# A change to a kernel

A Trainium2 kernel in Tile for eight cores. Each change is traced through the code before it is run; then its result is given, and at the end why.

## The inputs

From the reference program:

~~~python
kernel_name = 'mk_audio_tower_d1_tok_audfeat1024_r4_910d22'
~~~

The reference program's inputs, by name, type and shape, before any split over the cores:

~~~text
x: bfloat16 [32, 250, 256]
L0_tok_ln_gamma: bfloat16 [512]
L0_tok_ln_beta: bfloat16 [512]
L0_tok_W: bfloat16 [256, 512]
L0_tok_b: bfloat16 [256]
L0_attn_W_q: bfloat16 [256, 256]
L0_attn_W_k: bfloat16 [256, 256]
L0_attn_W_v: bfloat16 [256, 256]
L0_attn_b_q: bfloat16 [256]
L0_attn_b_k: bfloat16 [256]
L0_attn_b_v: bfloat16 [256]
L0_ffn_shared_up: bfloat16 [1024, 256]
L0_ffn_shared_gate: bfloat16 [1024, 256]
L0_ffn_shared_down: bfloat16 [256, 1024]
L0_ffn_routed_up: bfloat16 [7, 1024, 256]
L0_ffn_routed_gate: bfloat16 [7, 1024, 256]
L0_ffn_routed_down: bfloat16 [7, 256, 1024]
L0_ffn_router_w: bfloat16 [7, 256]
~~~

## The kernel

This version passes the check below.

~~~python
from concourse import bass, mybir
from concourse.dve_ops import TENSOR_TENSOR_REDUCE
from concourse.libnrt import PhysicalAddress, get_dma_mask_from_physical, logical_to_physical_core_id
from concourse.masks import make_identity
F32 = mybir.dt.float32
BF = mybir.dt.bfloat16
F16 = mybir.dt.float16
I32 = mybir.dt.int32
ACT = mybir.ActivationFunctionType
ALU = mybir.AluOpType
AX = mybir.AxisListType
CORES = ("core_a", "core_b", "hbm")
NB, T, D, FI, E, DFF = 4, 125, 256, 512, 7, 1024
TOK = NB * T
SL = 2 * TOK
GROUP = [list(range(8))]
GROUPS = [[7], [0, 1], [2, 3, 4], [5, 6]]
def input_shard_spec():
    return {
        "x": (CORES, None, None),
        "L0_ffn_shared_gate": (CORES, None),
        "L0_ffn_shared_up": (CORES, None),
        "L0_ffn_shared_down": (None, CORES),
        "L0_ffn_routed_gate": (None, CORES, None),
        "L0_ffn_routed_up": (None, CORES, None),
        "L0_ffn_routed_down": (None, None, CORES),
    }
def two(ap):
    return ap.rearrange("p (j t) -> p j t", j=2)
def kernel(tc, ins, outs):
    nc = tc.nc
    with (
        tc.sbuf_pool(name="const", bufs=1) as cp,
        tc.sbuf_pool(name="work", bufs=2) as wp,
        tc.psum_pool(name="psum", bufs=1) as pp,
    ):
        k = Kernel(tc, nc, ins, outs[0], cp, wp, pp)
        with tc.manual_schedule(engines={nc.tensor.engine, nc.scalar.engine, nc.vector.engine, nc.gpsimd.engine}):
            with tc.sbuf_pool(name="early", bufs=1) as ep:
                k.front(ep)
            with tc.sbuf_pool(name="late", bufs=1, reuse_waits="tile") as lp:
                k.ffn(lp)
class Kernel:
    def __init__(self, tc, nc, ins, out, cp, wp, pp):
        self.tc, self.nc, self.ins, self.out = tc, nc, ins, out
        self.cp, self.wp, self.pp = cp, wp, pp
    def bank(self, shape, dt, tag="g"):
        return self.pp.tile(shape, dt, name=tag, tag=tag, bufs=4 if tag == "g" else 2)
    def front(self, ep):
        nc, ins, cp, wp, tc = self.nc, self.ins, self.cp, self.wp, self.tc
        zero = ep.tile([128, 512], BF, name="zero")
        nc.vector.memset(zero[:], 0.0)
        xt = ep.tile([T, NB, FI], BF, name="xt")
        wtok = ep.tile([128, 2, FI], BF, name="wtok")
        xin = [ins["x"][b].rearrange("(t r) c -> t (r c)", r=2) for b in range(NB)]
        nc.scalar.preload_act_table_set("natural_log_exp_and_others")
        nc.scalar.dma_start(out=xt[:, 1, :], in_=xin[1])
        nc.scalar.dma_start(out=wtok[:], in_=ins["L0_tok_W"].rearrange("(k p) f -> p k f", p=128))
        for b in (0, 2, 3):
            nc.sync.dma_start(out=xt[:, b, :], in_=xin[b])
        gb = cp.tile([8, 128], BF, name="gb")
        rows = cp.tile([16, 128], BF, name="rows")
        nc.gpsimd.dma_start(out=gb[0:4, :], in_=ins["L0_tok_ln_gamma"].rearrange("(c p) -> c p", p=128))
        nc.gpsimd.dma_start(out=gb[4:8, :], in_=ins["L0_tok_ln_beta"].rearrange("(c p) -> c p", p=128))
        ident = self.ident = cp.tile([128, 128], BF, name="ident")
        make_identity(nc, ident[:])
        eps = cp.tile([128, 1], F32, name="eps")
        nc.gpsimd.memset(eps[:], 1e-5)
        ones = cp.tile([1, 128], BF, name="ones")
        nc.gpsimd.memset(ones[:], 1.0)
        btok = cp.tile([1, D], BF, name="btok")
        nc.gpsimd.dma_start(out=btok[:], in_=ins["L0_tok_b"].rearrange("(o d) -> o d", o=1))
        nc.gpsimd.dma_start(out=rows[0:2, :], in_=ins["L0_attn_b_q"].rearrange("(c p) -> c p", p=128))
        nc.gpsimd.dma_start(out=rows[2:16, :], in_=ins["L0_ffn_router_w"].rearrange("e (c p) -> (e c) p", p=128))
        bv = cp.tile([T, D], BF, name="bv")
        nc.gpsimd.dma_start(out=bv[:], in_=ins["L0_attn_b_v"].rearrange("(o d) -> o d", o=1).broadcast_to([T, D]))
        wq = ep.tile([128, 2, D], BF, name="wq")
        wk = ep.tile([128, 2, D], BF, name="wk")
        wv = ep.tile([128, 2, D], BF, name="wv")
        gn = ep.tile([128, 8, D], BF, name="gn")
        un = ep.tile([128, 8, D], BF, name="un")
        dn = ep.tile([128, 2, 8, 128], BF, name="dn")
        nc.sync.dma_start(out=gn[:, 7, :], in_=ins["L0_ffn_shared_gate"][:, :])
        nc.sync.dma_start(out=un[:, 7, :], in_=ins["L0_ffn_shared_up"][:, :])
        nc.sync.dma_start(out=dn[:, :, 7, :], in_=ins["L0_ffn_shared_down"].rearrange("(k p) f -> p k f", p=128))
        nc.sync.dma_start(out=wq[:], in_=ins["L0_attn_W_q"].rearrange("(k p) f -> p k f", p=128))
        nc.sync.dma_start(out=wk[:], in_=ins["L0_attn_W_k"].rearrange("(k p) f -> p k f", p=128))
        nc.sync.dma_start(out=wv[:], in_=ins["L0_attn_W_v"].rearrange("(k p) f -> p k f", p=128))
        for a, b in ((0, 2), (2, 7)):
            nc.sync.dma_start(out=gn[:, a:b, :], in_=ins["L0_ffn_routed_gate"][a:b].rearrange("e p h -> p e h"))
            nc.sync.dma_start(out=un[:, a:b, :], in_=ins["L0_ffn_routed_up"][a:b].rearrange("e p h -> p e h"))
            for k in range(2):
                nc.sync.dma_start(out=dn[:, k, a:b, :], in_=ins["L0_ffn_routed_down"][a:b, k * 128:(k + 1) * 128, :].rearrange("e p f -> p e f"))
        mine = self.mine = [ep.tile([128, len(g), 768], BF, name=f"mine{i}") for i, g in enumerate(GROUPS)]
        full = self.full = [cp.tile([128, 8, len(g), 768], BF, name=f"full{i}") for i, g in enumerate(GROUPS)]
        self.w = {e: full[i][:, :, j, :] for i, g in enumerate(GROUPS) for j, e in enumerate(g)}
        self.nw = 0
        def warm(n, tag=None):
            junk = self.bank([128, 512], F32) if tag else self.pp.tile([128, 512], F32, name="junk", tag=f"acc{self.nw % 2}")
            self.nw += not tag
            for _ in range(n):
                nc.tensor.matmul(junk[:], zero[:, 0:128], zero[:], start=True, stop=True)
        halves = []
        def wtrans(e):
            i, j = next((i, g.index(e)) for i, g in enumerate(GROUPS) if e in g)
            p = self.pp.tile([128, 768], BF, name="wt", tag=f"acc{self.nw % 2}")
            self.nw += 1
            for k in range(2):
                nc.tensor.transpose(p[:, k * 128:(k + 1) * 128], gn[:, e, k * 128:(k + 1) * 128], ident[:])
            for k in range(2):
                nc.tensor.transpose(p[:, 256 + k * 128:256 + (k + 1) * 128], un[:, e, k * 128:(k + 1) * 128], ident[:])
            for k in range(2):
                nc.tensor.transpose(p[:, 512 + k * 128:512 + (k + 1) * 128], dn[:, k, e, :], ident[:])
            for h in range(2):
                halves.append(lambda copy, h=h: copy(mine[i][:, j, h * 384:(h + 1) * 384], p[:, h * 384:(h + 1) * 384]))
        def evac(n=1, copy=nc.scalar.copy):
            for _ in range(n):
                halves.pop(0)(copy)
        def stats(src, mv, j, name):
            st = wp.tile([T, 6], F32, name=name + "st")
            nc.vector.bn_stats(st[:], src)
            return lambda: nc.vector.bn_aggr(mv[:, j, :], st[:])
        def rsqrt(mv, name):
            n = mv.shape[1]
            r = wp.tile([T, n], F32, name=f"{name}rs{n}")
            nc.scalar.activation(r[:], mv[:, :, 1], ACT.Ln, bias=eps[0:T, :])
            nc.scalar.activation(r[:], r[:], ACT.Exp, scale=-0.5)
            return r
        def normalise(dst, src, mv, r, j):
            nc.vector.tensor_scalar(dst, src, mv[:, j, 0:1], r[:, j:j + 1], ALU.subtract, ALU.mult)
        h1 = self.h2 = cp.tile([T, NB, D], F32, name="h1")
        hnT = ep.tile([128, 2, TOK], BF, name="hnT")
        xn = [ep.tile([T, 2, FI], BF, name=f"xn{g}") for g in range(2)]
        hn = [x[:, :, 0:D] for x in xn]
        xnT = [ep.tile([128, 4, 2, T], BF, name=f"xnT{g}") for g in range(2)]
        mv1 = [wp.tile([T, 2, 2], F32, name=f"mv1{g}") for g in range(2)]
        mv2 = [wp.tile([T, 2, 2], F32, name=f"mv2{g}") for g in range(2)]
        mv3 = [wp.tile([T, 2, 2], F32, name=f"mv3{g}") for g in range(2)]
        wtT = ep.tile([128, 4, D], BF, name="wtT")
        wtg = ep.tile([128, 4, D], BF, name="wtg")
        colf = cp.tile([128, 4], F32, name="colf")
        colb = cp.tile([128, 4], BF, name="colb")
        brow = cp.tile([1, D], BF, name="brow")
        S = [slice(2 * g * T, (2 * g + 2) * T) for g in range(2)]
        B2 = [slice(2 * g, 2 * g + 2) for g in range(2)]
        def x_transpose(g, j):
            p = self.bank([128, 4, T + 1], BF)
            for c in range(4):
                nc.tensor.transpose(p[:, c, 0:T], xn[g][:, j, c * 128:(c + 1) * 128], ident[0:T, 0:T])
            return lambda: (nc.scalar.copy if j else nc.vector.tensor_copy)(xnT[g][:, :, j, :], p[:, :, 0:T])
        def project(g, j):
            q = self.bank([T, D], F32)
            for c in range(4):
                nc.tensor.matmul(q[:], xnT[g][:, c, j, :], wtg[:, c, :], start=(c == 0), stop=False)
            def finish():
                nc.tensor.matmul(q[:], ones[:, 0:T], brow[:], start=False, stop=True)
                nc.scalar.activation(h1[:, 2 * g + j, :], q[:], ACT.Relu)
            return finish
        def hn_transpose(g):
            p = self.bank([128, 2, 2, T + 1], BF)
            for c in range(2):
                for j in range(2):
                    nc.tensor.transpose(p[:, c, j, 0:T], hn[g][:, j, c * 128:(c + 1) * 128], ident[0:T, 0:T])
            nc.vector.tensor_copy(hnT[:, :, S[g]].rearrange("p c (j t) -> p c j t", j=2), p[:, :, :, 0:T])
        qT = ep.tile([128, 2, TOK], BF, name="qT")
        kT = ep.tile([128, 2, TOK], BF, name="kT")
        bqs = cp.tile([128, 2], BF, name="bqs")
        rwt = cp.tile([128, 14], BF, name="rwt")
        self.rw = rwt[:].rearrange("p (e c) -> p c e", c=2)
        vt = ep.tile([T, NB, D], BF, name="vt")
        pe = ep.tile([T, NB, T], BF, name="pe")
        peT = ep.tile([T, NB, T], BF, name="peT")
        nmax = cp.tile([T, NB], F32, name="nmax")
        rinv = cp.tile([T, NB], F32, name="rinv")
        onec = cp.tile([128, 1], BF, name="onec")
        nc.gpsimd.memset(onec[:], 1.0)
        hn3 = self.hn3 = cp.tile([T, NB, D], F16, name="hn3")
        hn3T = self.hn3T = cp.tile([128, 2, TOK], BF, name="hn3T")
        ident16 = self.ident16 = cp.tile([128, 128], F16, name="ident16")
        nc.gpsimd.tensor_copy(ident16[:], ident[:])
        def qk(g):
            pk = self.bank([128, 2, 2 * T], F32)
            pq = self.bank([128, 2, 2 * T], F32)
            for p, w in ((pk, wk), (pq, wq)):
                for m in range(2):
                    for k in range(2):
                        nc.tensor.matmul(p[:, m, :], w[:, k, m * 128:(m + 1) * 128], hnT[:, k, S[g]], start=(k == 0), stop=(k == 1))
            nc.scalar.copy(kT[:, :, S[g]], pk[:])
            return lambda: nc.vector.tensor_scalar(qT[:, :, S[g]], pq[:], 0.0625, None, ALU.mult)
        def values(g):
            p = self.bank([T, 2, D], F32, "m")
            for j in range(2):
                b = 2 * g + j
                for k in range(2):
                    nc.tensor.matmul(p[:, j, :], hnT[:, k, b * T:(b + 1) * T], wv[:, k, :], start=(k == 0), stop=(k == 1))
            return lambda: nc.scalar.copy(vt[:, B2[g], :], p[:])
        def scores(g):
            sp = self.bank([T, 2, T], F32)
            for j in range(2):
                b = 2 * g + j
                kb = slice(b * T, (b + 1) * T)
                for k in range(2):
                    nc.tensor.matmul(sp[:, j, :], bqs[:, k:k + 1].broadcast_to([128, T]), kT[:, k, kb], start=(k == 0), stop=False)
                for k in range(2):
                    nc.tensor.matmul(sp[:, j, :], qT[:, k, kb], kT[:, k, kb], start=False, stop=(k == 1))
            return sp
        def rowmax(g, sp):
            nc.vector.tensor_reduce(nmax[:, B2[g]], sp[:], axis=AX.X, op=ALU.max, negate=True)
            for j in range(2):
                b = 2 * g + j
                nc.scalar.activation(pe[:, b, :], sp[:, j, :], ACT.Exp, bias=nmax[:, b:b + 1])
        def probs(g):
            p = self.bank([T, 2, T + 1], BF)
            for j in range(2):
                nc.tensor.transpose(p[:, j, 0:T], pe[:, 2 * g + j, :], ident[0:T, 0:T])
            nc.vector.tensor_copy(peT[:, B2[g], :], p[:, :, 0:T])
        def attend(g):
            z = self.bank([T, 2], F32, "m")
            p = self.bank([T, 2, D], F32)
            for j in range(2):
                nc.tensor.matmul(z[:, j:j + 1], peT[:, 2 * g + j, :], onec[0:T, :], start=True, stop=True)
            for j in range(2):
                b = 2 * g + j
                nc.tensor.matmul(p[:, j, :], peT[:, b, :], vt[:, b, :], start=True, stop=True)
            def add(j):
                b = 2 * g + j
                nc.vector.scalar_tensor_tensor(h1[:, b, :], p[:, j, :], rinv[:, b:b + 1], h1[:, b, :], ALU.mult, ALU.add)
            return lambda: nc.vector.reciprocal(rinv[:, B2[g]], z[:]), add
        def stats3(g):
            fs = [stats(h1[:, 2 * g + j, :], mv3[g], j, "c") for j in range(2)]
            for f in fs:
                f()
            return rsqrt(mv3[g], "c")
        def ln3(g, r):
            for j in range(2):
                b = 2 * g + j
                normalise(hn3[:, b, :], h1[:, b, :], mv3[g], r, j)
        def hn3_transpose(g):
            p = self.bank([128, 2, 2, T + 1], F16)
            for j in range(2):
                for c in range(2):
                    nc.tensor.transpose(p[:, c, j, 0:T], hn3[:, 2 * g + j, c * 128:(c + 1) * 128], ident16[0:T, 0:T])
            (nc.vector.tensor_copy if g else nc.scalar.copy)(hn3T[:, :, S[g]].rearrange("p c (j t) -> p c j t", j=2), p[:, :, :, 0:T])
        gather = tc.collective(replica_groups=GROUP, shared_outs=[f[:] for f in full], sems=len(GROUPS))
        cc = gather.__enter__()
        def send(i):
            cc.remote_dma_broadcast_einops(full[i][:], mine[i][:], remote_sem=cc.sems[i], repeat="R p e f -> S p R e f")
        warm(7)
        rp = self.bank([128, 8], BF, "m")
        nc.tensor.transpose(rp[:], gb[:], ident[0:8, 0:8])
        warm(1)
        def norm1(b, r):
            normalise(xn[b // 2][:, b % 2, :], xt[:, b, :], mv1[b // 2], r, b % 2)
        def stats1(b):
            return stats(xt[:, b, :], mv1[b // 2], b % 2, "a")
        def stats2(b):
            return stats(h1[:, b, :], mv2[b // 2], b % 2, "b")
        def scaled(c):
            nc.scalar.activation(wtg[:, c, :], pw[c // 2][:, c % 2, :], ACT.Copy, scale=colf[:, c:c + 1])
        a0 = stats1(0)
        a1 = stats1(1)
        a0()
        a1()
        r = rsqrt(mv1[0], "a")
        nc.vector.tensor_copy(colf[:], rp[:, 0:4])
        a0 = stats1(2)
        pw = []
        for h in range(2):
            p = self.pp.tile([128, 2, D], BF, name="pw", tag=f"acc{self.nw % 2}")
            self.nw += 1
            for c in range(2):
                for k in range(2):
                    nc.tensor.transpose(p[:, c, k * 128:(k + 1) * 128], wtok[:, k, (2 * h + c) * 128:(2 * h + c + 1) * 128], ident[:])
            pw.append(p)
        norm1(0, r)
        norm1(1, r)
        t0 = x_transpose(0, 0)
        t1 = x_transpose(0, 1)
        warm(3, "g")
        a1 = stats1(3)
        for c in range(4):
            scaled(c)
        t0()
        a0()
        a1()
        t1()
        r = rsqrt(mv1[1], "a")
        nc.vector.tensor_copy(colb[:], rp[:, 4:8])
        for h in range(2):
            nc.vector.tensor_copy(wtT[:, 2 * h:2 * h + 2, :], pw[h][:])
        q0 = project(0, 0)
        q1 = project(0, 1)
        bp = self.bank([1, D], F32, "m")
        nc.tensor.matmul(bp[:], ones[:, 0:1], btok[:], start=True, stop=False)
        for c in range(4):
            nc.tensor.matmul(bp[:], colb[:, c:c + 1], wtT[:, c, :], start=False, stop=(c == 3))
        nc.scalar.copy(brow[:], bp[:])
        norm1(2, r)
        norm1(3, r)
        t2 = x_transpose(1, 0)
        q0()
        q1()
        t3 = x_transpose(1, 1)
        t2()
        t3()
        a0 = stats2(0)
        a1 = stats2(1)
        a0()
        a1()
        r = rsqrt(mv2[0], "b")
        q2 = project(1, 0)
        q2()
        q3 = project(1, 1)
        q3()
        wtrans(7)
        warm(1, "g")
        for j in range(2):
            normalise(hn[0][:, j, :], h1[:, j, :], mv2[0], r, j)
        a0 = stats2(2)
        rp = self.bank([128, 16], BF, "m")
        nc.tensor.transpose(rp[:], rows[:], ident[0:16, 0:16])
        hn_transpose(0)
        evac(2)
        send(0)
        a1 = stats2(3)
        a0()
        a1()
        nc.vector.tensor_scalar(bqs[:], rp[:, 0:2], 0.0625, None, ALU.mult)
        nc.vector.tensor_copy(rwt[:], rp[:, 2:16])
        r = rsqrt(mv2[1], "b")
        for j in range(2):
            normalise(hn[1][:, j, :], h1[:, 2 + j, :], mv2[1], r, j)
        q0 = qk(0)
        q0()
        v0 = values(0)
        hn_transpose(1)
        v0()
        wtrans(0)
        wtrans(1)
        evac(1)
        for b in range(NB):
            nc.gpsimd.tensor_add(h1[:, b, :], h1[:, b, :], bv[:])
        self.constants()
        sp0 = scores(0)
        rowmax(0, sp0)
        q1 = qk(1)
        q1()
        v1 = values(1)
        v1()
        evac(1)
        probs(0)
        sp1 = scores(1)
        rowmax(1, sp1)
        evac(2)
        send(1)
        recip, add = attend(0)
        wtrans(2)
        recip()
        add(0)
        probs(1)
        add(1)
        recip, add = attend(1)
        wtrans(3)
        evac(2)
        recip()
        r0 = stats3(0)
        add(0)
        add(1)
        wtrans(4)
        warm(3, "g")
        evac(1)
        r1 = stats3(1)
        evac(1)
        ln3(0, r0)
        hn3_transpose(0)
        wtrans(5)
        ln3(1, r1)
        evac(2)
        nc.scalar.preload_act_table_set("silu_and_others")
        hn3_transpose(1)
        self.router()
        wtrans(6)
        evac(4, nc.vector.tensor_copy)
        send(2)
        send(3)
        for i in range(len(GROUPS)):
            cc.wait_inc(cc.sems[i], 16, acquire=[full[i][:]])
        gather.__exit__(None, None, None)
    def router(self):
        nc, cp = self.nc, self.cp
        lp = self.bank([T, NB, E], F32, "m")
        for b in range(NB):
            for k in range(2):
                nc.tensor.matmul(lp[:, b, :], self.hn3T[:, k, b * T:(b + 1) * T], self.rw[:, k, :], start=(k == 0), stop=(k == 1))
        iot = cp.tile([T, 2, NB, E], F32, name="iot")
        nc.gpsimd.iota(iot[:], pattern=[[0, 2], [0, NB], [1, E]], base=0, channel_multiplier=0, allow_small_or_imprecise_dtypes=True)
        lg = cp.tile([T, NB, 8], F32, name="lg")
        nc.gpsimd.memset(lg[:, :, E:], -3.0e38)
        nc.vector.tensor_copy(lg[:, :, 0:E], lp[:])
        mx = cp.tile([T, NB, 8], F32, name="mx")
        ix = cp.tile([T, NB, 8], mybir.dt.uint32, name="ix")
        for b in range(NB):
            nc.vector.max(mx[:, b, :], lg[:, b, :])
        for b in range(NB):
            nc.vector.max_index(ix[:, b, :], mx[:, b, :], lg[:, b, :])
        top = ix[:, :, 0:2].rearrange("p b i -> p i b").unsqueeze(3).broadcast_to([T, 2, NB, E])
        oh = self.oh = cp.tile([T, 2, NB, E], F32, name="oh")
        lt = cp.tile([T, 2, NB, E], F32, name="lt")
        mk = self.mk = cp.tile([T, NB, E], BF, name="mk")
        cm = self.cm = cp.tile([T, NB, E], BF, name="cm")
        nc.vector.tensor_tensor(oh[:], iot[:], top, ALU.is_equal)
        nc.vector.tensor_tensor(lt[:], iot[:], top, ALU.is_gt)
        nc.vector.tensor_tensor(mk[:], oh[:, 0], oh[:, 1], ALU.add)
        nc.vector.tensor_tensor(cm[:], lt[:, 0], lt[:, 1], ALU.add)
        ld = self.ld = cp.tile([T, NB, E], F32, name="ld")
        nc.vector.tensor_tensor(ld[:], lg[:, :, 0:E], mx[:, :, 0:1].broadcast_to([T, NB, E]), ALU.subtract)
        self.th = cp.tile([T, NB, E], F32, name="th")
    def slots_pe(self):
        nc = self.nc
        mk, cm = self.mk, self.cm
        sl = self.sl = self.bank([T, NB, E], F32, "m")
        nc.tensor.matmul(sl[:], self.upper[0:T, 0:T], mk[:], start=True, stop=False)
        for b in range(3):
            nc.tensor.matmul(sl[:, b + 1:, :], self.allone[0:T, 0:T], mk[:, b:b + 1, :].broadcast_to([T, 3 - b, E]), start=False, stop=False, skip_group_check=True)
        for b in range(NB):
            nc.tensor.matmul(sl[:], self.allone[0:T, 0:T], cm[:, b:b + 1, :].broadcast_to([T, NB, E]), start=False, stop=(b == 3))
        cn = self.cn = self.bank([T, 2, E], F32, "m")
        for i, src in enumerate((mk, cm)):
            for b in range(NB):
                nc.tensor.matmul(cn[:, i, :], self.allone[0:T, 0:T], src[:, b, :], start=(b == 0), stop=(b == 3))
    def constants(self):
        nc, cp = self.nc, self.cp
        allone = self.allone = cp.tile([128, 128], BF, name="allone")
        nc.gpsimd.memset(allone[:], 1.0)
        upper = self.upper = cp.tile([128, 128], BF, name="upper")
        nc.gpsimd.affine_select(upper[:], allone[:], pattern=[[1, 128]], compare_op=ALU.is_gt, fill=0.0, base=0, channel_multiplier=-1)
        slots16 = self.slots16 = cp.tile([T, SL], F16, name="slots16")
        nc.gpsimd.iota(slots16[:], pattern=[[1, SL]], base=0, channel_multiplier=0, allow_small_or_imprecise_dtypes=True)
        slotid = self.slotid = cp.tile([T, 8], F32, name="slotid")
        nc.gpsimd.iota(slotid[:], pattern=[[T, 8]], base=0, channel_multiplier=1, allow_small_or_imprecise_dtypes=True)
        xg = self.xg = cp.tile([128, 2, SL + TOK], BF, name="xg")
        nc.gpsimd.memset(xg[:, :, SL:], 0.0)
        yt = self.yt = [cp.tile([128, 2, TOK], BF, name=f"yt{i}") for i in range(2)]
        for t in yt:
            nc.gpsimd.memset(t[:], 0.0)
    def ffn(self, lp):
        tc, nc, cp, wp, pp = self.tc, self.nc, self.cp, self.wp, self.pp
        slots16, slotid, xg, yt = self.slots16, self.slotid, self.xg, self.yt
        acc = [pp.tile([T, 2, D], F32, name=f"acc{g}", tag=f"acc{g}") for g in range(2)]
        P = cp.tile([T, NB, SL], F16, name="P")
        s12 = cp.tile([T, 2, NB], F32, name="s12")
        cnt = cp.tile([1, 2, 8], I32, name="cnt")
        rng = cp.tile([T, 2, E], F32, name="rng")
        hbufs = [cp.tile([128, 8, TOK], BF, name="hs0"), lp.tile([128, 8, TOK], BF, name="hs1")]
        def slots_dve():
            nc.vector.memset(cnt[:], 1)
            tmp = cp.tile([T, 2, NB, E], F32, name="tmp")
            nc.vector.tensor_tensor(tmp[:], self.oh[:], self.sl[:].unsqueeze(1).broadcast_to([T, 2, NB, E]), ALU.mult)
            nc.vector.reduce_sum(s12[:], tmp[:], axis=AX.X)
            nc.vector.tensor_scalar(cnt[:, 0, 0:E], self.cn[0:1, 0, :], 1.0, None, ALU.max)
            nc.vector.tensor_copy(cnt[:, 1, 0:E], self.cn[0:1, 1, :])
            nc.vector.tensor_copy(rng[:, 0, :], self.cn[:, 1, :])
            nc.vector.tensor_tensor(rng[:, 1, :], self.cn[:, 0, :], rng[:, 0, :], ALU.add)
        pq = [wp.tile([T, TOK], F16, name=f"pq{i}", bufs=1) for i in range(2)]
        def build_p(h, b):
            c = slice(h * TOK, (h + 1) * TOK)
            q = pq[b % 2]
            nc.vector.tensor_scalar(q[:], slots16[:, c], s12[:, 0, b:b + 1], None, ALU.is_equal)
            nc.vector.tensor_scalar(P[:, b, c], slots16[:, c], s12[:, 1, b:b + 1], None, ALU.is_equal)
            if b % 2:
                for x in (b - 1, b):
                    nc.vector.tensor_tensor(P[:, x, c], P[:, x, c], pq[x % 2][:], ALU.add)
        def dispatch(h):
            for d in range(2):
                p = next_bank([128, TOK], F32) if h else self.bank([128, TOK], F32, "m")
                for b in range(NB):
                    nc.tensor.matmul(p[:], self.hn3[:, b, d * 128:(d + 1) * 128], P[:, b, h * TOK:(h + 1) * TOK], start=(b == 0), stop=(b == 3))
                nc.scalar.copy(xg[:, d, h * TOK:(h + 1) * TOK], p[:])
        ring = []
        def next_bank(shape, dt):
            ring.append(0)
            i = (len(ring) + 1) % 6
            return self.bank(shape, dt) if len(ring) <= 10 or i < 4 or self.last else pp.tile(shape, dt, name="ga", tag=f"acc{i - 4}")
        self.last = False
        w = self.w[7]
        hs = hbufs[0]
        def sgate(r):
            g = self.bank([128, TOK], F32)
            u = self.bank([128, TOK], F32)
            for k in range(2):
                nc.tensor.matmul(g[:], w[:, r, k * 128:(k + 1) * 128], self.hn3T[:, k, :], start=(k == 0), stop=(k == 1))
            for k in range(2):
                nc.tensor.matmul(u[:], w[:, r, 256 + k * 128:256 + (k + 1) * 128], self.hn3T[:, k, :], start=(k == 0), stop=(k == 1))
            s = wp.tile([128, TOK], BF, name="s")
            v = wp.tile([128, TOK], BF, name="v")
            nc.scalar.activation(s[:], g[:], ACT.Silu)
            nc.scalar.copy(v[:], u[:])
            nc.vector.tensor_tensor(hs[:, r, :], s[:], v[:], ALU.mult)
        def sdown(r):
            for b in range(NB):
                nc.tensor.matmul(acc[b // 2][:, b % 2, :], hs[:, r, b * T:(b + 1) * T], w[:, r, 512:768],
                                 start=(r == 0 and b % 2 == 0), stop=(r == 7), skip_group_check=True)
        why = "counts and offsets of a 500-token top-2 dispatch, clamped to at least 1 when written"
        def load_regs(eng, row, lo, hi):
            return nc.values_load_multi_w_load_instructions(
                cnt[0:1, row, :], engines=[eng.engine], min_val=lo, max_val=hi, skip_runtime_bounds_check_because=why)[1]
        def widths(eng):
            ns = load_regs(eng, 0, 1, TOK)
            for i in range(0, 8, 4):
                eng.move_shape([eng.shape_register(e) for e in range(i, i + 4)], [[(1, ns[e]), (1, 1), (1, 1), (1, 1)] for e in range(i, i + 4)])
        xes, hss, ms = {}, {}, {}
        def fetch(e):
            xes[e] = wp.tile([128, 2, TOK], BF, name="xe")
            if e == 0:
                nc.vector.tensor_copy(xes[e][:], xg[:, :, 0:TOK])
            else:
                nc.gpsimd.tensor_copy(xes[e][:], xg[:, :, bass.ds(offp[e], TOK)])
        pieces = [(h, b) for h in range(2) for b in range(NB)]
        for r in range(8):
            if r == 7:
                build_p(*pieces.pop(0))
                fetch(0)
                build_p(*pieces.pop(0))
            sgate(r)
            if r == 0:
                nc.scalar.activation(self.th[:], self.ld[:], ACT.Tanh, scale=0.5)
            if r == 1:
                self.slots_pe()
                slots_dve()
            if 1 <= r < 7:
                build_p(*pieces.pop(0))
            if r == 3:
                widths(nc.tensor)
            if r == 4:
                widths(nc.scalar)
            if r == 5:
                widths(nc.vector)
                offv = load_regs(nc.vector, 1, 0, SL)
                offp = load_regs(nc.gpsimd, 1, 0, SL)
            if r == 6:
                dispatch(0)
            if r >= 2:
                sdown(r - 2)
        def dyn(eng, e, ap):
            return ap.shape_from_register(eng.shape_register(e))
        iw = cp.tile([T, 2, 2 * (T + E)], F16, name="iw")
        for q in range(2):
            for c in (0, T + 2 * E):
                nc.gpsimd.tensor_copy(iw[:, q, c:c + T], self.ident16[0:T, 0:T])
        W = iw[:, :, T:T + 2 * E].rearrange("t q (j e) -> t q j e", j=2)
        ws = cp.tile([T, 8], F32, name="ws")
        em = cp.tile([T, 8, E], F32, name="em")
        sw = cp.tile([T, 8, 2, E], F32, name="sw")
        def weight_ops():
            v = nc.vector
            ex = cp.tile([T, NB, E], F32, name="ex")
            den = cp.tile([T, NB, E], F32, name="den")
            zs = cp.tile([T, NB], F32, name="zs")
            ts = cp.tile([T, NB], F32, name="ts")
            em2 = cp.tile([T, 8, E], F32, name="em2")
            sid = slotid[:].unsqueeze(2).broadcast_to([T, 8, E])
            return [
                lambda: v.tensor_scalar(den[:], self.th[:], -1.0, 1.0, ALU.mult, ALU.add),
                lambda: v.reciprocal(den[:], den[:]),
                lambda: v.scalar_tensor_tensor(ex[:], self.th[:], 1.0, den[:], ALU.add, ALU.mult),
                lambda: v.reduce_sum(zs[:], ex[:], axis=AX.X),
                lambda: v.tensor_tensor(ex[:], ex[:], self.mk[:], ALU.mult),
                lambda: v.reduce_sum(ts[:], ex[:], axis=AX.X),
                lambda: v.scalar_tensor_tensor(ts[:], zs[:], 1e-9, ts[:], ALU.mult, ALU.add),
                lambda: v.reciprocal(ts[:], ts[:]),
                lambda: v.tensor_tensor(W, ex[:].rearrange("t (q j) e -> t q j e", j=2), ts[:].rearrange("t (q j) -> t q j", j=2).unsqueeze(3).broadcast_to([T, 2, 2, E]), ALU.mult),
                lambda: v.tensor_tensor(em[:], sid, rng[:, 0:1, :].broadcast_to([T, 8, E]), ALU.is_ge),
                lambda: v.tensor_tensor(em2[:], sid, rng[:, 1:2, :].broadcast_to([T, 8, E]), ALU.is_lt),
                lambda: v.tensor_tensor(em[:], em[:], em2[:], ALU.mult),
            ]
        later = []
        def then(n, op):
            later.append([n, op])
        def run_later():
            for x in [x for x in later if x[0] == 0]:
                x[1]()
            later[:] = [[n - 1, op] for n, op in later if n]
        def block(s):
            for q in range(2):
                p = next_bank([T, 2 * (T + E)], F32)
                for j in range(2):
                    c = slice(j * T, j * T + T + E)
                    ci = slice(j * (T + E), (j + 1) * (T + E))
                    nc.tensor.matmul(p[:, c], P[:, 2 * q + j, s * T:(s + 1) * T], iw[:, q, ci], start=(j == 0), stop=(j == 1), skip_group_check=True)
                def out(p=p, q=q):
                    src = p[:].rearrange("t (j c) -> t j c", j=2)[:, :, 0:T]
                    dst = cs[:, s, 2 * q * T:(2 * q + 2) * T].rearrange("t (j c) -> t j c", j=2)
                    (nc.vector.tensor_copy if q else nc.scalar.copy)(dst, src)
                    nc.vector.tensor_tensor(sw[:, s, q, :], p[:, T:T + E], em[:, s, :], ALU.mult)
                then(0, out)
            if s == 7:
                then(2, lambda: nc.vector.reduce_sum(ws[:], sw[:].rearrange("t s q e -> t s (q e)"), axis=AX.X))
        ya = lp.tile([128, 2, SL + TOK], BF, name="ya")
        ys = lp.tile([T, 8, D], BF, name="ys")
        cs = lp.tile([T, 8, TOK], BF, name="cs")
        def rgate(e, r):
            pe = lambda ap: dyn(nc.tensor, e, ap)
            w, x = self.w[e], xes[e]
            if r == 0:
                hss[e] = hbufs[(e + 1) % 2]
            g = next_bank([128, TOK], F32)
            u = next_bank([128, TOK], F32)
            for k in range(2):
                nc.tensor.matmul(pe(g[:]), w[:, r, k * 128:(k + 1) * 128], pe(x[:, k, :]), start=(k == 0), stop=(k == 1))
            for k in range(2):
                nc.tensor.matmul(pe(u[:]), w[:, r, 256 + k * 128:256 + (k + 1) * 128], pe(x[:, k, :]), start=(k == 0), stop=(k == 1))
            s = wp.tile([128, TOK], BF, name="s")
            nc.scalar.activation(dyn(nc.scalar, e, s[:]), dyn(nc.scalar, e, g[:]), ACT.Silu)
            dv = lambda ap: dyn(nc.vector, e, ap)
            nc.vector.custom_op(TENSOR_TENSOR_REDUCE, out=dv(hss[e][:, r, :]), in0=dv(u[:]), in1=dv(s[:]), s0=0.0, s1=1.0)
        def rdown(e, r):
            pe = lambda ap: dyn(nc.tensor, e, ap)
            w = self.w[e]
            if r == 0:
                ms[e] = [self.bank([128, TOK], F32, "m") for c in range(2)]
            for c in range(2):
                nc.tensor.matmul(pe(ms[e][c][:]), w[:, r, 512 + c * 128:512 + (c + 1) * 128], pe(hss[e][:, r, :]), start=(r == 0), stop=(r == 7))
            if r == 7:
                y = yt[e % 2]
                for c in range(2):
                    if c and e == E - 1:
                        nc.vector.tensor_copy(dyn(nc.vector, e, y[:, c, :]), dyn(nc.vector, e, ms[e][c][:]))
                    else:
                        nc.scalar.activation(dyn(nc.scalar, e, y[:, c, :]), dyn(nc.scalar, e, ms[e][c][:]), ACT.Copy)
                if e >= E - 2:
                    then(0, lambda: nc.vector.tensor_copy(ya[:, :, bass.ds(offv[e], TOK)], y[:]))
                else:
                    nc.gpsimd.tensor_copy(ya[:, :, bass.ds(offp[e], TOK)], y[:])
        def slots_major(s):
            p = self.bank([T, D], BF)
            for c in range(2):
                nc.tensor.transpose(p[:, c * 128:(c + 1) * 128], ya[:, c, s * T:(s + 1) * T], self.ident[:])
            if s % 2:
                nc.vector.tensor_scalar(ys[:, s, :], p[:], ws[:, s:s + 1], None, ALU.mult)
            else:
                nc.scalar.activation(ys[:, s, :], p[:], ACT.Copy, scale=ws[:, s:s + 1])
        sums = []
        def add_block(b, s):
            if not sums:
                sums.extend(pp.tile([T, 2, D], F32, name=f"sum{g}", tag=f"acc{g}") for g in range(2))
            nc.tensor.matmul(sums[b // 2][:, b % 2, :], cs[:, s, b * T:(b + 1) * T], ys[:, s, :], start=(s == 0 and b % 2 == 0), stop=(s == 7), skip_group_check=True)
        def add_blocks(lo, hi):
            for s in range(lo, hi):
                for b in range(NB):
                    add_block(b, s)
        pending = []
        sh = lp.tile([T, NB, D], F32, name="sh")
        fin = [lp.tile([T, D], BF, name=f"fin{b}") for b in range(NB)]
        allf = [lp.tile([T, 7, D], BF, name=f"allf{b}") for b in range(NB)]
        wops = weight_ops()
        when = [(2, 5), (3, 4), (3, 6), (4, 4), (4, 6), (5, 3), (5, 5), (5, 7)]
        sdown(6)
        for e in range(E):
            self.last = e == E - 1
            for r in range(8):
                rgate(e, r)
                run_later()
                if (e, r) == (0, 0):
                    sdown(7)
                if e == 0 and r < 2:
                    g = slice(2 * r, 2 * r + 2)
                    nc.scalar.copy(sh[:, g, :], acc[r][:])
                    nc.gpsimd.tensor_tensor(self.h2[:, g, :], sh[:, g, :], self.h2[:, g, :], ALU.add)
                if (e, r) == (0, 2):
                    dispatch(1)
                if (e, r) == (0, 5):
                    fetch(1)
                if r == 0 and 1 <= e < E - 1:
                    fetch(e + 1)
                if wops and e:
                    wops.pop(0)()
                if (e, r) in when:
                    block(when.index((e, r)))
                if e == 6 and r >= 5:
                    slots_major(r - 5)
                    if r == 7:
                        slots_major(3)
                pending.append((e, r))
                while len(pending) > (4 if pending[0][1] == 0 else 3):
                    rdown(*pending.pop(0))
        for x in pending:
            rdown(*x)
        run_later()
        add_blocks(0, 2)
        for s in range(4, 8):
            slots_major(s)
        for b in (0, 2):
            for s in (2, 3):
                add_block(b, s)
        for b in (0, 2, 1, 3):
            for s in range(2 if b % 2 else 4, 8):
                add_block(b, s)
            nc.vector.tensor_tensor(fin[b][:], sums[b // 2][:, b % 2, :], self.h2[:, b, :], ALU.add)
        self.deliver(fin, allf)
    def deliver(self, fin, allf):
        tc, nc = self.tc, self.nc
        o = self.out.rearrange("(r b) t d -> b t r d", b=NB)
        order = (0, 2, 1, 3)
        with tc.collective(replica_groups=GROUP, shared_outs=[a[:] for a in allf], sems=NB) as cc:
            for arm in tc.SwitchCoreId([nc.gpsimd.engine, nc.sync.engine], n=256):
                rank = arm.logical % 8
                chip = arm.logical - rank
                phys = [logical_to_physical_core_id(chip + r, arm.node_id_4, trn_type="TRN2") for r in range(8)]
                masks = [get_dma_mask_from_physical(p, phys[0]) for p in phys]
                assert phys[rank] == arm.pa.phys
                to = PhysicalAddress.from_phys(phys[0])
                if rank:
                    for b in order:
                        cc.remote_dma(allf[b][:, rank - 1, :], fin[b][:], remote_sem=cc.sems[b], pid=to.pnc, routing_id=to.rid, dma_engine_mask=masks[rank])
                else:
                    inc = sum(m.bit_count() for m in masks[1:])
                    cc.wait_entry_barrier(synchronizes=[a[:] for a in allf])
                    for b in order:
                        nc.sync.dma_start(out=o[b][:, 0], in_=fin[b][:])
                    for b in order:
                        cc.wait_inc(cc.sems[b], inc, acquire=[allf[b][:]])
                    for b in order:
                        nc.sync.dma_start(out=o[b][:, 1:], in_=allf[b][:])
~~~

## The check

Each version is built for the chip and then run in the instruction-level simulator with its race detector on. The run must end, and the outputs must be finite and agree with the reference within bounds. A version can fail by a data race, a semaphore race, a deadlock, NaN or inf, wrong values, a read of memory that it has not written, or a refusal by the build. The simulator fills memory that was never written with NaN and refuses most reads of bytes that still belong to an earlier tile. Tile gives a tile its slot at its first write; tiles of one tag take their slots in the order in which the code first writes them, while other ready work may be reordered; a deadlock over slots is found when the kernel is built.

## Change 1, to the kernel above

~~~diff
--- before.py
+++ after.py
@@ -587,12 +587,10 @@
                     c = slice(j * T, j * T + T + E)
                     ci = slice(j * (T + E), (j + 1) * (T + E))
                     nc.tensor.matmul(p[:, c], P[:, 2 * q + j, s * T:(s + 1) * T], iw[:, q, ci], start=(j == 0), stop=(j == 1), skip_group_check=True)
-                def out(p=p, q=q):
-                    src = p[:].rearrange("t (j c) -> t j c", j=2)[:, :, 0:T]
-                    dst = cs[:, s, 2 * q * T:(2 * q + 2) * T].rearrange("t (j c) -> t j c", j=2)
-                    (nc.vector.tensor_copy if q else nc.scalar.copy)(dst, src)
-                    nc.vector.tensor_tensor(sw[:, s, q, :], p[:, T:T + E], em[:, s, :], ALU.mult)
-                then(0, out)
+                src = p[:].rearrange("t (j c) -> t j c", j=2)[:, :, 0:T]
+                dst = cs[:, s, 2 * q * T:(2 * q + 2) * T].rearrange("t (j c) -> t j c", j=2)
+                then(q, lambda dst=dst, src=src: nc.scalar.copy(dst, src))
+                then(1 - q, lambda p=p, q=q: nc.vector.tensor_tensor(sw[:, s, q, :], p[:, T:T + E], em[:, s, :], ALU.mult))
             if s == 7:
                 then(2, lambda: nc.vector.reduce_sum(ws[:], sw[:].rearrange("t s q e -> t s (q e)"), axis=AX.X))
         ya = lp.tile([128, 2, SL + TOK], BF, name="ya")
@@ -662,12 +660,12 @@
                 run_later()
                 if (e, r) == (0, 0):
                     sdown(7)
-                if e == 0 and r < 2:
-                    g = slice(2 * r, 2 * r + 2)
-                    nc.scalar.copy(sh[:, g, :], acc[r][:])
-                    nc.gpsimd.tensor_tensor(self.h2[:, g, :], sh[:, g, :], self.h2[:, g, :], ALU.add)
                 if (e, r) == (0, 2):
                     dispatch(1)
+                if e == 0 and 2 <= r < 4:
+                    g = slice(2 * r - 4, 2 * r - 2)
+                    nc.scalar.copy(sh[:, g, :], acc[r - 2][:])
+                    nc.gpsimd.tensor_tensor(self.h2[:, g, :], sh[:, g, :], self.h2[:, g, :], ALU.add)
                 if (e, r) == (0, 5):
                     fetch(1)
                 if r == 0 and 1 <= e < E - 1:
~~~

### Trace

1. The hunks, in order.
 - Hunk 1 is in `block(s)`. The closure `out` becomes two queued operations per `q`. The copy of `p` into `cs` is always on the Scalar engine, with delay `q`. The product into `sw` stays on Vector, with delay `1 - q`. It touches the `next_bank` tiles (tags `g`, `acc0`, `acc1`), `cs`, `sw` and `em`.
 - Hunk 2 is in the `e == 0` trips. The copy of `acc[r]` into `sh` and the add into `h2` move from r = 0, 1 to r = 2, 3, and now follow `dispatch(1)`. It touches `acc0`, `acc1`, `sh` and `self.h2`.

2. Do the lambdas bind the right values? `dst`, `src`, `p` and `q` are default arguments, fixed at each pass of the loop. `s` is the parameter of `block`, so each call owns its own. In the multiply, `p` is the tile of its own `q`. The call `x[1]()` passes no arguments, so the defaults stand.

3. Are the operands legal? `nc.scalar.copy(dst, src)` reads fp32 PSUM [T, 2, T] and writes bf16 SBUF; the Trainium skill lets ScalarE read PSUM. For q = 1 the destination is columns 2T to 4T of `cs[:, s]`, that is 250 to 499 of TOK = 500. For q = 0 it is 0 to 249. The source covers 0:T in each group of T + E = 132 columns, and 264 fp32 take 1056 bytes, within one bank. The multiply reads columns 125 to 131, the 7 weights.

4. When do the queued operations run? `run_later` executes entries at 0 and then lowers the others. A block at trip t therefore gives, after `rgate` of t+1, copy q0 and multiply q1; after `rgate` of t+2, multiply q0 and copy q1. Both tiles now live one `rgate` longer than before.

5. Is `ws` summed before the last `sw` write? Block 7 is called at (5, 7), with `then(2, ...)`. The multiplies run at (6, 0) and (6, 1), the reduction at (6, 2). `slots_major(0)` reads `ws` at (6, 5). The block before, at (5, 5), finishes at (5, 7). Every column of `sw` is written before the sum.

6. Is `em` complete? `wops` holds 12 operations, popped one per trip from (1, 0), so the last goes at (2, 3). Block 0 is at (2, 5), and its first multiply is later still. `W` inside `iw` is the ninth, at (1, 8 - 8 + 0) by a careless count.

7. Correction to step 6: the ninth pop is at (2, 0), since e = 1 gives eight. It precedes the matmul that reads `iw` at (2, 5), so the step holds.

8. Does the longer life stall the bank ring for e < 6? Each `rgate` takes 2 entries, each block 2. If a block takes entries n, n+1, the next `rgate` takes n+2, n+3 and the one after n+4, n+5. Then `run_later` issues the last readers, and n+6 comes afterwards. The closest blocks are two trips apart, such as (4, 4) and (4, 6), or (5, 3), (5, 5), (5, 7): the second block calls after `run_later` in its own trip. With a ring of six, `acc0` and `acc1` included, the old readers always stand ahead of the reuse in program order.

9. Which tags does block 7 take? Before it: 48 `rgate` calls give 96, `dispatch(1)` 2, seven blocks 14, total 112. Entries 113 and 114 have i = 114 % 6 = 0 and 1, so both are `g`. The `rgate` at (5, 7) has entries 111 and 112, with i = 4 and 5, on `acc0` and `acc1`. Then `self.last` becomes true and only the four `g` slots serve.

10. Can (6, 1) obtain banks? At (6, 0), `g` and `u` take the two other `g` slots, whose readers are issued. At (6, 1) two more are wanted. Block 7's p0 still awaits its multiply and p1 its copy, both placed after `rgate(6, 1)`. The Vector and Scalar queues are in program order under `manual_schedule`, so if (6, 1) had to take the block's slots, its matmul would wait for a multiply queued behind its own `custom_op`, a cycle.

11. Must it take those slots? Slots are handed out at first write from a free pool, so a tile takes any released slot of its tag. At (6, 0), `nc.scalar.activation(... g ...)` is the last reader of `g` and the `custom_op` the last reader of `u`. Both precede `rgate(6, 1)` and depend only on (6, 0)'s matmuls. They release two slots, and (6, 1) can use them. PE then waits for (6, 0)'s evacuation, a stall and not a cycle. A strictly rotating allocator would hang here; the printed lines do not show the allocator itself, so this is the open point.

12. Does anything else take `g` or `m` between them? `rdown` uses tag `m` for `ms` only. At (6, 0) `pending` drains rdown entries of e = 5 and its reads of `hss[5]` are independent of the block tiles. After (6, 1), `run_later` ends p0 and p1, so (6, 2) has all four. `slots_major` from (6, 5) releases its tile at once.

13. Hunk 2: when are `acc0` and `acc1` next claimed? At (0, 2) the ring reaches 6, then 8 with `dispatch(1)`; at (0, 3) it is 10, (0, 4) 12, (0, 5) 14. Entries 11 to 14 have i = 0 to 3. Entry 15, at (0, 6), has i = 4 and takes `acc0`; 16 takes `acc1`. The copies at (0, 2) and (0, 3) precede them. `acc` is complete since `sdown(7)` at (0, 0).

14. Indices: r = 2 gives slice(0, 2) with `acc[0]`; r = 3 gives slice(2, 4) with `acc[1]`. All of `h2` is covered once.

15. Who reads `h2` and shares the Pool queue? `h2` is next read in the final `tensor_tensor` into `fin`. The adds stand before `fetch(1)` at (0, 5), and wait only on Scalar copies that follow `dispatch(1)`'s copies. Those depend on `hn3` and `P`, not on these Pool adds. No cycle arises. `sh` has its own tag, and its dependence on earlier bytes of the "early" pool is tracked by Tile as for its sibling tiles.

16. Races: each access to `p`, `acc`, `sh` and `cs` is a tracked tile access, so semaphores order them, except between two TensorE instructions, which get queue order only. The two readers of `p`, one on Scalar and one on Vector, now stand in different trips; Scalar and Vector reads of one bank are what the Trainium skill's PSUM page counts as a collision if simultaneous, and tracked same-bank pairs are serialised. `cs` is first read in `add_blocks` after the loop.

17. Weighing: values, bounds and order hold. The riskiest new access is the bank claim of `rgate(6, 1)` while block 7's tiles live; it is closed by (6, 0)'s `activation` and `custom_op`, which release two `g` slots first. The forecast is a pass, with the slot deadlock at build as the remaining risk.

Verdict before the run: it passes the check (chance of passing: 74 in 100).

### Result

The version passed the check.

## Why change 1 passed

A near version deadlocked:

~~~text
concourse.bass_interp.DeadlockException: Deadlock detected!
Tile xe_1377 (needed by I-1378, InstTensorCopy from kernel.py::517) is waiting for a slot of tag 'xe' (without tag= or offset=, a tile's tag is its name) of pool 'work' (bufs=2); all of that tag's slots are held by xe_1154, xe_1263.
Tile ga_1348 (needed by I-1349, InstMatmult from kernel.py::589) is waiting for a slot of tag 'acc1' of pool 'psum' (bufs=1); all of that tag's slots are held by ga_1313.
If the tiles on a line above must be live at the same time, raise bufs= for their tag or give some of them another tag.
[cut]
~~~

From that version to this one:

~~~diff
--- before.py
+++ after.py
@@ -591,7 +591,7 @@
                 dst = cs[:, s, 2 * q * T:(2 * q + 2) * T].rearrange("t (j c) -> t j c", j=2)
                 then(q, lambda dst=dst, src=src: nc.scalar.copy(dst, src))
-                then(q + 1, lambda p=p, q=q: nc.vector.tensor_tensor(sw[:, s, q, :], p[:, T:T + E], em[:, s, :], ALU.mult))
+                then(1 - q, lambda p=p, q=q: nc.vector.tensor_tensor(sw[:, s, q, :], p[:, T:T + E], em[:, s, :], ALU.mult))
             if s == 7:
-                then(3, lambda: nc.vector.reduce_sum(ws[:], sw[:].rearrange("t s q e -> t s (q e)"), axis=AX.X))
+                then(2, lambda: nc.vector.reduce_sum(ws[:], sw[:].rearrange("t s q e -> t s (q e)"), axis=AX.X))
         ya = lp.tile([128, 2, SL + TOK], BF, name="ya")
         ys = lp.tile([T, 8, D], BF, name="ys")
~~~

The tight place is PSUM reuse between `block` calls two trips apart. A block at trip t takes ring entries n and n+1, and the two following `rgate` calls take n+2 to n+5. At t+2 the next block takes n+6 and n+7, so it wants the same tags. Blocks 1 and 2, at (3, 4) and (3, 6), take entries 63, 64 and 69, 70; both pairs fall on `acc0`, `acc1`, whose tags have one slot each.

The rule, from the code and the message: under `manual_schedule` a last reader of the old tile must not be queued behind work that waits for the new first write; issuing every last reader before that write ensures this. `then(q, ...)` and `then(1 - q, ...)` put the later reader of either tile at delay 1. The `run_later()` of trip t+2 issues it, and that call stands before `block(...)`.

In the near version, `then(q + 1, ...)` gave the q = 1 multiply delay 2, so it ran at t+3, behind block 2's matmul. The message shows this: `ga_1348`, needed by an `InstMatmult` at `kernel.py::589`, waits for `acc1`, held by `ga_1313`. These are likely the q = 1 tiles of blocks 2 and 1. The `acc0` tile had delay 1 there too and is not named. The `xe_1377` wait, likely `fetch(5)` at (4, 0), is likely downstream. The deadlock was found while building, so no program of that version reached a chip.

The trace in hindsight. The forecast was right, and step 8 decided it: the next block calls after `run_later` in its own trip. It cited (4, 4) and (4, 6), whose tiles are on `g`; it never worked out that (3, 4) and (3, 6) are the pair on the single-slot `acc` tags.

Step 6 is false in "at (1, 8 - 8 + 0)": the ninth operation pops at (2, 0), as step 7 says. The other numbers recount correctly, among them 112 entries before block 7 and `acc0` claimed again at entry 15.

Step 11 rested on a guess about the allocator, and step 17 ranked that claim at (6, 1) as the riskiest. The pass settles that it does not hang.

To carry over. When a deferred reader of a tile from a rotating set of PSUM tags is delayed further, find the entry that next takes the same single-slot tag, counting the other deferred blocks as well as the regular calls, and check that the last reader is issued before that entry's first write.
